# A change to a kernel

A Trainium2 kernel in raw Bass. Each change is traced through the code before it is run; then its result is given, and at the end why.

## The inputs

From the reference program:

~~~python
kernel_name = 'mk_prb_d1_jaxref_r4_0d889c'
_drawn_inputs = setup_inputs
def setup_inputs(seed: int=0):
    np.random.seed(seed)
    _w = jnp.asarray
    def _L0_attn_setup():
        import jax, jax.numpy as jnp
        import numpy as np
        B, S, E, H = (2, 512, 512, 16)
        NOPE, ROPE, VD = (128, 64, 128)
        QH = NOPE + ROPE
        LORA = 128
        ROPE_THETA = 10000.0
        EPS = 1e-06
        def _rope(xp, cos, sin):
            d2 = xp.shape[-1] // 2
            x1, x2 = (xp[..., :d2], xp[..., d2:])
            return jnp.concatenate([x1 * cos - x2 * sin, x2 * cos + x1 * sin], axis=-1)
        key = jax.random.key(seed)
        ks = jax.random.split(key, 5)
        sd = lambda n: 1.0 / np.sqrt(n)
        return {'x': jax.random.normal(ks[0], (B, S, E), jnp.float32), 'wq': jax.random.normal(ks[1], (E, H * QH), jnp.float32) * sd(E), 'wkv_a': jax.random.normal(ks[2], (E, LORA + ROPE), jnp.float32) * sd(E), 'wkv_b': jax.random.normal(ks[3], (LORA, H * (NOPE + VD)), jnp.float32) * sd(LORA), 'wo': jax.random.normal(ks[4], (H * VD, E), jnp.float32) * sd(H * VD), 'kv_norm_scale': jnp.ones((LORA,), jnp.float32)}
    _L0_attn_in = _L0_attn_setup()
    def _L0_ffn_setup():
        import math
        import jax, jax.numpy as jnp
        import numpy as np
        DIM = 512
        RANK = 8
        B, T = (4, 1024)
        def _orthogonal(key, n):
            a = jax.random.normal(key, (n, n), dtype=jnp.float32)
            q, r = jnp.linalg.qr(a)
            q = q * jnp.sign(jnp.diagonal(r))[None, :]
            return q
        key = jax.random.key(seed)
        kx, kf = jax.random.split(key)
        x = jax.random.normal(kx, (B, T, DIM), dtype=jnp.float32)
        fkeys = jax.random.split(kf, RANK)
        factors = jnp.stack([_orthogonal(fkeys[r], DIM) * (r + 1) ** (-0.5) for r in range(RANK)])
        bias = jnp.zeros((DIM,), dtype=jnp.float32)
        return {'x': x, 'factors': factors, 'bias': bias}
    _L0_ffn_in = _L0_ffn_setup()
    _d = {'L0_attn_x': _L0_attn_in['x'], 'L0_attn_wq': _L0_attn_in['wq'], 'L0_attn_wkv_a': _L0_attn_in['wkv_a'], 'L0_attn_wkv_b': _L0_attn_in['wkv_b'], 'L0_attn_wo': _L0_attn_in['wo'], 'L0_attn_kv_norm_scale': _L0_attn_in['kv_norm_scale'], 'L0_ffn_factors': _L0_ffn_in['factors'], 'L0_ffn_bias': _L0_ffn_in['bias']}
    _x0 = _d['L0_attn_x']
    _d['L0_attn_x'] = jax.random.normal(jax.random.fold_in(jax.random.key(seed), 1), (1, 2048, 512), dtype=_x0.dtype)
    del _x0
    return _d
def setup_inputs(seed=0):
    import zlib
    import numpy as np
    out = dict(_drawn_inputs(seed))
    spreads = {'L0_attn_kv_norm_scale': (1.0, 0.2), 'L0_ffn_bias': (0.0, 0.1)}
    factors = {}
    for name, (base, spread) in spreads.items():
        noise = np.random.default_rng([zlib.crc32(name.encode()), seed]).standard_normal(out[name].shape)
        drawn = base * np.exp(spread * noise) if base else spread * noise
        out[name] = jnp.asarray(drawn.astype(out[name].dtype))
    for name, factor in factors.items():
        out[name] = (out[name] * factor).astype(out[name].dtype)
    return out
~~~

## The kernel

This version passes the check below. Parts that the changes do not touch are left out, as marked.

~~~python
from contextlib import ExitStack
import numpy as np
import concourse.bass as bass
from concourse import mybir
F32, F32R = mybir.dt.float32, mybir.dt.float32r
F16, BF16 = mybir.dt.float16, mybir.dt.bfloat16
ALU = mybir.AluOpType
ACT = mybir.ActivationFunctionType
AX_X = mybir.AxisListType.X
P = 128
S, E, H = 2048, 512, 16
NOPE, ROPE, VD, LORA, RANK = 128, 64, 128, 128, 8
QH, HALF = NOPE + ROPE, ROPE // 2
CH = 512
NT, NC, KE, QT = S // P, S // CH, E // P, CH // P
NP = NT // 2
SCALE = QH ** -0.5
# ... lines 18 to 23 stand in the diff
I32 = mybir.dt.int32
NF = RANK * KE
ORDER = (3, 2, 1, 0)
NU = NC * H
FFN = tuple(range(NT // 2, NT)) + tuple(range(QT, 2 * QT)) + tuple(range(QT))
SBANKS, OB, MB = 4, 4, 5
MBANKS = 3
NEX, NST = 4, 8
def chunk(i):
    return ORDER[i // H]
def pieces(c, r):
    w = [CH] * c + [(r + 1) * P]
    if c and r == 0:
        w[c - 1:] = [CH - P, 2 * P]
    return [(sum(w[:p]), n) for p, n in enumerate(w)]
FIRST = [sum(QT * (chunk(m) + 1) for m in range(i)) for i in range(NU + 1)]
# ... lines 40 to 45 stand in the diff
def pe_at(e):
    return (e - 1, 0) if e % H == 0 else (e - 2, 3)
def value_tiles(i, r):
    if not 1 <= i <= NU:
# ... lines 50 to 54 left out
def fills(i, r):
    out = []
    if r == 0:
# ... lines 58 to 71 stand in the diff
            out.append(("sqf", 0))
        if i // H == NC - 1 and i + 1 < NU and (i + 1) % H:
            out.append(("parts", i + 1))
# ... lines 75 to 79 left out
    if r == 1:
        if i % 2 == 0 and i + 2 < H:
            out += [("nrm", i + 2), ("wpe", i + 2)]
        if i == 0:
# ... lines 84 to 90 stand in the diff
        if i % 2 and i + 3 < H:
            out.append(("sqp", i + 3))
    if r == 2 and i % 2 == 0 and i + 2 < H:
        out.append(("wpe_low", i + 2))
# ... lines 95 to 99 left out
    if r == 2:
        if 1 <= i <= H:
            out.append(("wvo", i - 1))
        if i + 2 < H:
            out.append(("wabs", i + 2))
        if i + 1 < NU and (i + 1) % H == 0:
            out.append(("parts", i + 1))
# ... lines 107 to 112 stand in the diff
            out.append(("sv", i + 3))
    if i == 0:
        out += [("bias", n) for n in range(2 * QT) if min((n + 1) // 3, 2) == r]
    for k in range(2, NC):
# ... lines 117 to 123 stand in the diff
        if t < NT:
# ... lines 125 to 136 stand in the diff
            pre.append(("pe", 0))
        if t == NT + 2:
            pre.append(("q", 0))
    body = [k for i in range(NU + 2) for r in range(QT) for k in fills(i, r) if k[0] in IN_BANKS]
    return pre, body
def build(nc, x, wq, wkv_a, wkv_b, wo, kvs, factors, bias, rope_t, rope_n, out):
    ctx = ExitStack()
    with ctx:
        def sb(name, shape, dt):
            return ctx.enter_context(nc.sbuf_tensor(name, shape, dt))
# ... lines 147 to 152 left out
        xT = sb("xT", [P, 2, KE, CH], F16)
        acc = sb("acc", [P, 2, QT, E], F32)
        st = sb("st", [P, NST, QT, 2, P], F16)
        ex = sb("ex", [P, NEX, CH], F32)
# ... lines 157 to 178 stand in the diff
        rot = sb("rot", [P, 2, CH], F32)
        junk = sb("junk", [P, CH], BF16)
# ... lines 181 to 184 left out
        tsum = sb("tsum", [P, 2, QT], F32)
        rden = sb("rden", [P, 2, QT], F32)
        ident = sb("ident", [P, P], F32)
        cmask = sb("cmask", [P, CH], BF16)
        eps = sb("eps", [P, 3], F32)
# ... lines 190 to 195 left out
        ps = ctx.enter_context(nc.psum_tensor("ps", [P, 8, CH], F32))
        q = sb("q", [P, 2, 3, CH], F16)
        with ExitStack() as stage_one:
            bias_sb = stage_one.enter_context(nc.sbuf_tensor("bias_all", [P, E], F32))
            ropen = stage_one.enter_context(nc.sbuf_tensor("ropen", [P, NT, 3, HALF], F32))
# ... lines 201 to 208 stand in the diff
            fsum, fland = [region[:, 1, n, :, :, :].rearrange("p a k n -> p (a k n)").bitcast(F32).rearrange(
                "p (k n) -> p k n", k=KE) for n in range(2)]
        pT = sb("pT", [P, 2, 2 * NT, CH], F16)
        acc_st = st[:, :, :, :, :].rearrange("p s t a n -> p (s t a n)").bitcast(F32).rearrange(
            "p (c t n) -> p c t n", c=2, t=QT)
        wa_f = vH[:, :, :].rearrange("p t n -> p (t n)").bitcast(F32)[:, 0:KE * QH].rearrange(
            "p (k n) -> p k n", k=KE)
# ... lines 216 to 236 stand in the diff
        names += [f"d_pT{n}" for n in range(NST)]
        z = {n: ctx.enter_context(nc.semaphore("s_" + n)) for n in names}
# ... lines 239 to 244 left out
        def f(ap):
            return ap.bitcast(F32)
        def bank(key):
            return ps[:, bank_of[use[key]], :]
        def by4(ap):
            return ap.rearrange("p (k n) -> p k n", k=KE)
# ... lines 251 to 271 left out
        def kv_cols(m):
            return slice(0 if m < H else P, 2 * P if m >= 3 else P)
        block = ctx.enter_context(nc.Block())
        @block.tensor
        def _(e):
            def three(o, a, b, first=True, last=True):
                e.matmul(o, a[0], b[0], start=first, stop=False)
                e.matmul(o, a[0], b[1], start=False, stop=False)
                return e.matmul(o, a[1], b[0], start=False, stop=last)
# ... lines 281 to 288 left out
            def wq_transpose(h):
                b = free_bank(("tq", h))
                e.wait_ge(z[f"d_wq{h % 2}"], 16 * (h // 2 + 1))
                for k4 in range(KE):
                    ins = e.transpose(b[:, k4 * P:(k4 + 1) * P], wsq[:, h % 2, k4, :], ident[:, :])
                ins.then_inc(z["p_tq"], 1)
            def kv_transpose(m):
                b = free_bank(("tkv", m))
                if m < H:
                    e.wait_ge(z["g_sk"], m // 2 + 1)
                    ins = e.transpose(b[:, 0:P], wsk[:, m % 2, :], ident[:, :])
                if m >= 3:
                    e.wait_ge(z["g_sv"], m - 2)
                    ins = e.transpose(b[:, P:2 * P], wsv[:, :], ident[:, :])
                ins.then_inc(z["p_tkv"], 1)
            def norm(key, ready, columns):
                b = free_bank(key)
                for name in ready:
                    e.wait_ge(z[name], count(key))
                e.matmul(b[:, 0:columns.shape[-1]], ones[:, :], columns, start=True, stop=True).then_inc(
                    z["p_" + key[0]], 1)
            def w_abs(h):
                b = free_bank(("wabs", h))
                e.wait_ge(z["v_tq"], h + 1)
                e.wait_ge(z["v_tkv"], h + 1)
                for k4 in range(KE):
                    cols = slice(k4 * P, (k4 + 1) * P)
                    ins = three(b[:, cols], [wX[:, a, cols] for a in range(2)], [wKV[:, a, 0:P] for a in range(2)])
# ... lines 317 to 323 stand in the diff
            def transpose_x(t):
                b = free_bank(("xt", t))
                e.wait_ge(z["a_xn"], t + 1)
                for k4 in range(KE):
                    ins = e.transpose(b[:, k4 * P:(k4 + 1) * P], xn[:, t % 2, k4 * P:(k4 + 1) * P], ident[:, :])
                ins.then_inc(z["p_xt"], 1)
            def latent_product(t):
# ... lines 331 to 336 left out
                for k4 in range(KE):
                    ins = three(latent_bank(t // 2)[:, t % 2, :], [x_tile(t, a)[:, k4, :] for a in range(2)],
# ... lines 339 to 403 left out
            def values(i, part):
# ... lines 405 to 408 left out
                elif part.start == 0:
                    last = [k for k, b in zip(pre_uses, bank_of) if b == OB][-1]
                    e.wait_ge(z["v_" + last[0]], count(last))
                    e.wait_ge(z["v_vL"], NP)
                for j in part:
# ... lines 414 to 418 left out
                    ins = three(ps[:, OB, n0:], [vH[:, j, :], vL[:, j, :]],
                                [pT[:, i % 2, 2 * j + a, n0:] for a in range(2)], j == 0, j == tiles - 1)
                if part.stop == tiles:
                    ins.then_inc(z["p_pv"], 1)
            def head_output(n):
                i, t = divmod(n, QT)
                b = free_bank(("out", n))
# ... lines 426 to 435 stand in the diff
                elif kind == "pe":
                    q_rope(n)
                elif kind == "pv":
# ... lines 439 to 447 left out
                elif kind == "wabs":
                    w_abs(n)
                elif kind == "ffn":
                    ffn(n)
                elif kind == "nrm":
# ... lines 453 to 458 stand in the diff
                if t < NT:
# ... lines 460 to 472 stand in the diff
                    q_rope(0)
# ... lines 474 to 485 left out
        def _(e):
            def normalize(t):
# ... lines 488 to 490 left out
                e.activation(xn[:, t % 2, :], x_in(t), ACT.Identity, bias=rstd[:, 2, t:t + 1],
                             scale=rstd[:, 1, t:t + 1]).then_inc(z["a_xn"], 1)
# ... lines 493 to 535 left out
            def squares(kind, i):
                w, at, total, load, loads = {
# ... lines 538 to 548 left out
            def factor_squares():
                e.wait_ge(z["g_fac"], NF - KE)
                for kind in ("sqp", "sq0", "sq1", "sqk"):
                    e.wait_ge(z["a_" + kind], 2)
                square_sum(fsum.rearrange("p k n -> p (k n)"), 0, nrf[:, :]).then_inc(z["a_sqf"], 1)
            def w_pe(i):
                e.wait_ge(z["v_tau"], i // 2 + 1)
                if i:
# ... lines 557 to 569 stand in the diff
            def rope_parts(i):
                e.wait_ge(z["g_rot"], i // 2 + 1)
                if i >= 2:
                    e.wait_ge(z["p_s"], FIRST[i - 1])
                e.activation(q[:, i % 2, 2, :], rot[:, 0, :], ACT.Copy).then_inc(z["a_parts"], 1)
            def exps(i, r, p):
# ... lines 576 to 583 left out
                e.activation(ex[:, n % NEX, 0:keys], s_bank(n)[:, 0:keys], ACT.Exp,
                             bias=nm[:, (i * QT + r) % 4:(i * QT + r) % 4 + 1], scale=scales[:, pair(i), 2:3],
                             accum_out=ssum[:, i % 2, r, p:p + 1]).then_inc(z["a_exp"], 1)
            def high_parts(i, r, p):
# ... lines 588 to 592 left out
                e.activation(stage(n, keys)[:, :, 0, :], ex[:, n % NEX, 0:keys].rearrange("p (t n) -> p t n", n=P),
                             ACT.Copy).then_inc(z["a_pH"], 1)
            def read_output(i):
# ... lines 596 to 602 stand in the diff
                elif kind == "parts":
                    rope_parts(n)
                elif kind == "pv":
# ... lines 606 to 609 left out
                elif kind == "wpe":
                    w_pe(n)
                elif kind == "nf":
# ... lines 613 to 618 stand in the diff
                e.wait_ge(z["v_fsc"], 1)
                e.activation(ff[:, 0, :, :], fsum, ACT.Identity, bias=eps[:, 2:3], scale=fsc[:, 1:2]).then_inc(
                    z["a_ff"], 1)
            e.wait_ge(z["g_zero"], 1)
            e.activation(ssq[:, 0, 0:1], eps[:, 0:1], ACT.Sqrt, bias=eps[:, 0:1])
            e.wait_ge(z["g_const"], 1)
# ... lines 625 to 665 left out
            for i in range(NU + 2):
                for r in range(QT):
                    last = chunk(i) if i < NU else -1
                    for p in range(last + 1):
                        exps(i, r, p)
                        if p:
# ... lines 672 to 683 stand in the diff
            def norm_stats(p2):
                e.wait_ge(z[f"d_x{p2 % 2}"], 16 * (p2 // 2 + 1))
                for t in range(2 * p2, 2 * p2 + 2):
                    ins = e.bn_stats(stats[:, t, :], x_in(t))
                ins.then_inc(z["v_bn"], 1)
                e.wait_ge(z["v_bn"], p2 + 1)
                for t in range(2 * p2, 2 * p2 + 2):
                    ins = e.bn_aggr(mv[:, t, :], stats[:, t, :])
# ... lines 692 to 699 left out
            def root(y, n):
                return e.tensor_scalar(y.bitcast(I32), n.bitcast(I32), -0.5, ROOT, ALU.mult, ALU.add)
            def fourth_root(y, n):
                return e.tensor_scalar(y.bitcast(I32), n.bitcast(I32), 0.25, FOURTH, ALU.mult, ALU.add)
            def row_powers(i):
# ... lines 705 to 710 left out
                e.tensor_tensor(nrm[:, 3:4], rows[:, 1:2], rows[:, 1:2], ALU.mult).then_inc(z["v_r8"], 1)
            def scale_pair(i):
                t, sc = tot[:, i // 2, :], scales[:, i // 2, :]
                b = bank(("nrm", i))
                e.wait_ge(z["p_nrm"], i // 2 + 1)
                e.tensor_reduce(t[:, 0:1], b[:, 0:3], AX_X, ALU.add)
                e.tensor_tensor(t[:, 1:2], b[:, 3:4], tiny[:, :], ALU.max).then_inc(z["v_nrm"], 1)
# ... lines 718 to 736 stand in the diff
                e.wait_ge(z["v_na"], 1)
                e.tensor_scalar(lat[:, 4:5], lat[:, 0:1], (KS / RS) ** 2, None, ALU.mult)
                root(lat[:, 3:4], lat[:, 0:1]).then_inc(z["v_aroot"], 1)
# ... lines 740 to 744 left out
            def scale_factors():
                e.wait_ge(z["p_nf"], 1)
                e.tensor_tensor(fsc[:, 1:2], bank(("nf", 0))[:, 0:1], tiny[:, :], ALU.max).then_inc(z["v_nf"], 1)
# ... lines 748 to 754 left out
                e.wait_ge(z["a_ff"], 1)
                e.scalar_tensor_tensor(out=ff[:, 1, :, :], in0=fsum, scalar=fsc[:, 1:2], in1=ff[:, 0, :, :],
                                       op0=ALU.mult, op1=ALU.subtract).then_inc(z["v_ff"], 1)
            def wq_transpose(h):
                b = bank(("tq", h))
# ... lines 760 to 800 stand in the diff
                    z["v_xt"], 1)
            def latent(p2):
# ... lines 803 to 814 left out
                for a in range(2):
                    ins = e.tensor_tensor(ktmp[:, :, a, :], halves[:, :, 1 - a, :], ropen[:, ts, 1 + a, :], ALU.mult)
                ins.then_inc(z["v_kva"], 1)
                e.wait_ge(z["v_kva"], p2 + 1)
                for d in (1, 0):
                    ins = e.tensor_tensor(turned[:, :, :, d, :], turned[:, :, :, 0, :], ktmp, ALU.add)
# ... lines 821 to 839 left out
                e.scalar_tensor_tensor(out=a, in0=bank(("ffn", n)), scalar=fsc[:, 2:3], in1=a, op0=ALU.mult,
                                       op1=ALU.add).then_inc(z["v_ffn"], 1)
# ... lines 842 to 854 left out
                e.tensor_tensor(rot[ROPE:P, 1, :], b[0:ROPE, :], tab[ROPE:P, 1, :], ALU.mult).then_inc(z["v_pe"], 1)
# ... lines 856 to 868 left out
            def row_max(i, r):
# ... lines 870 to 879 left out
                if i < H and r == 0:
                    e.wait_ge(z["v_scale"], i // 2 + 1)
                e.scalar_tensor_tensor(out=nm[:, R % 4:R % 4 + 1], in0=m, scalar=scales[:, pair(i), 3:4], in1=head[:, 0:1],
                                       op0=ALU.mult, op1=ALU.add).then_inc(z["v_nm"], 1)
            def denominators(i):
                c = chunk(i)
                s = ssum[:, i % 2, :, 0:c + 1]
# ... lines 887 to 896 stand in the diff
                a = acc[:, k % 2, t, :]
                if i % H == 0 and k >= 2:
                    e.wait_ge(z["g_bias"], k * QT + t + 1)
# ... lines 900 to 907 left out
            def fill(kind, n):
# ... lines 909 to 926 left out
                elif kind == "ffn":
                    ffn(n)
                elif kind == "r8":
# ... lines 930 to 935 stand in the diff
            norm_scale(0)
            norm_stats(1)
            norm_scale(1)
            for t in range(NT + 4):
# ... lines 940 to 946 left out
                if t == 1:
                    e.wait_ge(z["a_wa"], 1)
                    e.scalar_tensor_tensor(out=wa[:, 1, :, :], in0=wa_f, scalar=lat[:, 0:1], in1=wa[:, 0, :, :],
                                           op0=ALU.mult, op1=ALU.subtract).then_inc(z["v_wa"], 1)
                if t == 4:
# ... lines 952 to 964 stand in the diff
                    w_pe(0)
# ... lines 966 to 987 left out
        def _(e):
# ... lines 989 to 998 left out
                e.tensor_tensor(fsum[:, k4, :], fsum[:, k4, :], fland[:, n, :], ALU.add).then_inc(z["g_fac"], 1)
# ... lines 1000 to 1008 left out
                e.tensor_tensor(a, a, biasb if n < 2 * QT else wso[:, :], ALU.add).then_inc(z["g_bias"], 1)
            def scale_keys(i):
# ... lines 1011 to 1014 left out
                e.tensor_tensor(w, w, scl[:, 0:1].broadcast_to([P, 2 * P]), ALU.mult).then_inc(z["g_sk"], 1)
            def scale_values(m):
                e.wait_ge(z["v_scl"], 1)
# ... lines 1018 to 1027 stand in the diff
            def rope_parts(i):
                e.wait_ge(z["a_parts"], i + 1)
                if i == 0:
                    e.wait_ge(z["g_rot"], 1)
# ... lines 1032 to 1067 left out
            for i in range(NU + 1):
                for r in range(QT):
# ... lines 1070 to 1072 left out
                    for kind, n in fills(i, r):
                        if kind == "sk":
# ... lines 1075 to 1082 stand in the diff
                            rope_parts(n)
                        elif kind == "bias":
                            add_bias(n)
        @block.sync
        def _(e):
# ... lines 1088 to 1101 left out
            def load_wk(m):
                if m >= 2:
                    e.wait_ge(z["p_tkv"], m - 1)
                    e.wait_ge(z["a_sqk"], m // 2)
                e.dma_start(wsk[:, m % 2, :], wkv_b[:, m * 2 * P:m * 2 * P + P]).then_inc(z[f"d_wk{m % 2}"], 16)
            def load_wv(m):
                if m > 3:
                    e.wait_ge(z["p_tkv"], m)
# ... lines 1110 to 1116 stand in the diff
                    e.wait_ge(z["v_wpe"], i // 2)
                for half in range(2):
                    for b in range(2):
                        at, src = (2 * half + b) * HALF, (i + b) * QH + NOPE + half * HALF
                        e.dma_start(wsp[:, :, at:at + HALF], wqv[:, :, src:src + HALF]).then_inc(z["d_wp"], 16)
            def load_factor(i):
# ... lines 1123 to 1128 left out
                if i >= KE + 4:
                    e.wait_ge(z["g_fac"], i - KE - 3)
                e.dma_start(fland[:, n, :], src).then_inc(z[f"d_f{n}"], 16)
            def load_table(c):
                e.dma_start(tab[:, :, :], rope_t[:, :, c * CH:(c + 1) * CH]).then_inc(z["d_tab"], 16)
            def store_abs(h):
                e.wait_ge(z["v_wabs"], h + 1)
# ... lines 1136 to 1142 stand in the diff
            def load_abs(i):
                if i < H + 2:
                    e.wait_ge(z[f"d_sA{i % 2}"], 16 * (H // 2))
                e.wait_ge(z["p_q"], i - 1)
                e.dma_start(wA[:, i % 2, :, :], wA_d[i % H]).then_inc(z[f"d_lA{i % 2}"], 16)
            def load_vo(i):
# ... lines 1149 to 1155 stand in the diff
                e.wait_ge(z["p_pe"], i // 2)
                e.dma_start(wP[:, :, :], wP_d[i % H // 2]).then_inc(z["d_lP"], 16)
# ... lines 1158 to 1230 left out
            for i in range(NU + 2):
                k, h = divmod(i, H)
                for r in range(QT):
# ... lines 1234 to 1262 left out
                    if r == 1 and h == H - 3 and k + 1 < NC:
                        e.wait_ge(z["v_pe"], (k + 1) * H // 2)
                        load_table(ORDER[k + 1])
                    if r == 0 and h == H - 2 and k + 1 < NC:
                        load_chunk(k + 1)
# ... lines 1268 to 1274 stand in the diff
                    if h == 1 and k >= 1:
# ... lines 1276 to 1302 left out
    ins = [nc.dram_tensor(n + "_in", a.shape, F32, kind="ExternalInput").ap() for n, a in arrays.items()]
# ... lines 1304 to 1307 left out
~~~

## The check

Each version is built for the chip and then run in the instruction-level simulator with its race detector on. The run must end, and the outputs must be finite and agree with the reference within bounds. A version can fail by a data race, a semaphore race, a deadlock, NaN or inf, wrong values, a read of memory that it has not written, or a refusal by the build. The simulator fills memory that was never written with NaN and refuses most reads of bytes that still belong to an earlier tile. The race detector takes semaphore waits and drains, with what follows from them, as order. Queue order serves between TensorE's matmuls and transposes, except in the row-tile case below; on another engine it does not order a compute instruction's write after an earlier compute instruction's read, whatever the distance. It also counts as data races, when nothing orders them, two engines on one PSUM bank and 32-partition quadrant, reads included; two matmuls from different row tiles of one tiling mode into one bank and quadrant; and two Pool instructions in which different Q7 cores both read or both write the same 16 partitions, the cores being counted from each operand's start partition. A wait on an engine's compute instruction covers its earlier compute instructions. Most reads of SBUF or PSUM bytes last written under another tensor's name are refused, padding included.

## Change 1, to the kernel above

~~~diff
--- before.py
+++ after.py
@@ -18,6 +18,7 @@
 NEG = -1.0e30
 XS, VS, KS, WS, PS, BACK = 2.0 ** 10, 2.0 ** 12, 2.0 ** 8, 2.0 ** 15, 2.0 ** 15, 2.0 ** -14
 RS = XS * WS * BACK
+LOW = 2.0 ** 11
 HEADROOM = float(np.log(PS))
 TINY = 1.0e-30
 ROOT, FOURTH = float(0x5F3759DF), float(0x2FA00000)
@@ -40,6 +41,8 @@
 PIECES = FIRST[NU]
 def piece(i, r, p):
     return FIRST[i] + r * (chunk(i) + 1) + p
+def shrink(c):
+    return 2.0 ** -(24 + (0, 1, 2, 2)[c])
 def rows_done(R):
     i, r = divmod(R, QT)
     return piece(i, r, chunk(i)) + 1
@@ -58,14 +61,14 @@
         if i + 1 < NU:
             out.append(("q", i + 1))
         if 1 <= i <= H:
-            out += [("wo", i - 1), ("wo_low", i - 1)]
+            out.append(("sqv", i - 1))
     if i == NU - 1:
         out += [("out", (i - 2) * QT + t) for t in range(QT) if r == 3]
     elif 2 <= i:
         out.append(("out", (i - 2) * QT + r))
     if r == 0:
-        if i + 2 <= H + 2:
-            out.append(("tkv", i + 2))
+        if 1 <= i <= H:
+            out.append(("nv", i - 1))
         if i % 2 == 0 and i + 2 < H:
             out += [("sqk", i + 2), ("r8", i + 2)]
         if i == 0:
@@ -84,7 +87,11 @@
             out.append(("nf", 0))
         if i + 2 < H:
             out.append(("tq", i + 2))
-        if 1 <= i <= NU:
+        if i + 2 <= H + 2:
+            out.append(("tkv", i + 2))
+        if 1 <= i <= H:
+            out += [("wo", i - 1), ("wo_low", i - 1)]
+        if H <= i <= NU:
             out.append(("den", i - 1))
         if i // H < NC - 1 and i + 1 < NU and (i + 1) % H:
             out.append(("parts", i + 1))
@@ -107,6 +114,12 @@
         if i % 2 and i + 3 < H:
             out.append(("sq0", i + 3))
     if r == 3:
+        if 1 <= i < H:
+            out.append(("den", i - 1))
+        if 1 <= i <= H:
+            out.append(("ws", i - 1))
+        if i < H:
+            out.append(("sqo", i))
         if i % 2 and i + 3 < H:
             out += [("sk", i + 3), ("sq1", i + 3)]
         if 4 <= i + 3 <= H + 2:
@@ -117,7 +130,7 @@
         if i == k * H + 1:
             out.append(("bias", k * QT + r))
     return out
-IN_BANKS = ("q", "pe", "tkv", "wvo", "tq", "wabs", "out", "ffn", "nrm", "nf")
+IN_BANKS = ("q", "pe", "tkv", "wvo", "tq", "wabs", "out", "ffn", "nrm", "nf", "nv")
 def bank_order():
     pre = []
     for t in range(NT + 4):
@@ -125,12 +138,12 @@
             pre.append(("xt", t))
         if t == 0:
             pre.append(("na", 0))
-        if t in (5, 9):
-            pre += [("tq", t // 4 - 1), ("tkv", t // 4 - 1)]
         if t == 7:
             pre.append(("nrm", 0))
         if t in (8, 11):
-            pre.append(("wabs", t // 3 - 2))
+            pre += [("tq", t // 3 - 2), ("tkv", t // 3 - 2)]
+        if t in (10, 13):
+            pre.append(("wabs", t // 3 - 3))
         if t % 2 == 1 and 0 <= t // 2 - 2 < NP:
             pre.append(("kT", t // 2 - 2))
         if t == NT + 1:
@@ -157,22 +170,28 @@
         wA = sb("wA", [P, 2, 2, E], F16)
         wP = sb("wP", [P, 2, E], F16)
         wa = sb("wa", [P, 2, KE, QH], F16)
-        wX = sb("wX", [P, 2, E], F32R)
-        wKV = sb("wKV", [P, 2, 2 * P], F32R)
+        wX = sb("wX", [P, 2, E], F16)
+        wKV = sb("wKV", [P, 2, 2 * P], F16)
         wsq = sb("wsq", [P, 2, KE, P], F32)
         wso = sb("wso", [P, E], F32)
         wsp = sb("wsp", [P, KE, P], F32)
         wsk = sb("wsk", [P, 2, P], F32)
         wsv = sb("wsv", [P, P], F32)
         sqr = sb("sqr", [P, KE * CH], BF16)
+        sqs = sb("sqs", [P, E + P], BF16)
         nrm = sb("nrm", [P, 4], F32)
         rows = sb("rows", [P, 2], F32)
         nra = sb("nra", [P, 1], F32)
         nrf = sb("nrf", [P, 1], F32)
         lat = sb("lat", [P, 5], F32)
         fsc = sb("fsc", [P, 4], F32)
-        tot = sb("tot", [P, H // 2, 6], F32)
-        scales = sb("scales", [P, H // 2, 4], F32)
+        tot = sb("tot", [P, H // 2, 8], F32)
+        scales = sb("scales", [P, H // 2, 5], F32)
+        nv = sb("nv", [P, 2], F32)
+        vtot = sb("vtot", [P, H, 6], F32)
+        vsc = sb("vsc", [P, H, 3], F32)
+        rtmp = sb("rtmp", [P, 2, QT], F32)
+        oS = sb("oS", [P, CH], F32)
         ones = sb("ones", [P, P], F32)
         tiny = sb("tiny", [P, 1], F32)
         tab = sb("tab", [P, 2, CH], F32)
@@ -201,8 +220,9 @@
             kt_sb = stage_one.enter_context(nc.sbuf_tensor("kt", [P, 2, 2, 2 * P], F32))
             biasb = bias_sb[:, :]
             kt = [kt_sb[:, n, :, :] for n in range(2)]
-        wV = sb("wV", [P, 2, 2, E], F32R)
-        oT = sb("oT", [P, 2, CH], F32R)
+        wV = sb("wV", [P, 2, 3, E], F16)
+        oT = sb("oT", [P, 2, CH], F16)
+        gap = sb("gap", [P, E], F32)
         with nc.sbuf_tensor("early", [P, 2, 4, 2, KE, CH], F16) as region:
             early = [region[:, 0, 0, :, :, :], region[:, 0, 1, :, :, :], region[:, 1, 3, :, :, :]]
             ff = region[:, 1, 2, :, :, :]
@@ -216,21 +236,22 @@
         xn = rot
         ktmp = junk[:, 2 * P:4 * P].bitcast(F32).rearrange("p (t a n) -> p t a n", t=2, a=2)
         wA_d = nc.dram_tensor("w_abs", [H, P, 2, E], F16).ap()
-        wV_d = nc.dram_tensor("w_vo", [H, P, 2, E], F32).ap()
+        wV_d = nc.dram_tensor("w_vo", [H, P, 3, E], F16).ap()
         wP_d = nc.dram_tensor("w_pe", [H // 2, P, 2, E], F16).ap()
         xT_d = nc.dram_tensor("x_t", [NC - 1, P, 2 * KE, CH], F16).ap()
         ff_d = nc.dram_tensor("f_sum", [P, 2 * KE, CH], F16).ap()
         names = [
             "p_tq", "p_tkv", "p_wabs", "p_wvo", "p_xt", "p_kva", "p_kT", "p_ffn", "p_pe", "p_q", "p_out",
-            "p_s", "p_pv", "p_na", "p_nf", "p_nrm",
-            "a_sqa", "a_sqp", "a_sq0", "a_sq1", "a_sqk", "a_sqf", "a_wa", "a_sd", "a_xn", "a_xt", "a_sq", "a_rms", "a_kk", "a_vH", "a_kT", "a_ff", "a_wpe", "a_wo",
+            "p_s", "p_pv", "p_na", "p_nf", "p_nrm", "p_nv",
+            "a_sqv", "a_sqo", "a_ws", "a_oS", "a_sqa", "a_sqp", "a_sq0", "a_sq1", "a_sqk", "a_sqf", "a_wa", "a_sd", "a_xn", "a_xt", "a_sq", "a_rms", "a_kk", "a_vH", "a_kT", "a_ff", "a_wpe", "a_wo",
             "a_q", "a_parts", "a_o", "a_exp", "a_pH",
             "v_wa", "v_bn", "v_var", "v_rstd", "v_nmr", "v_xt", "v_rr", "v_kva", "v_kk", "v_vL",
             "v_kT", "v_ff", "v_scl", "v_na", "v_aroot", "v_froot", "v_lat", "v_nf", "v_fsc", "v_r4", "v_r8", "v_nrm",
+            "v_nv", "v_vroot", "v_vw", "v_vinv", "v_vsc", "v_w2", "v_rd",
             "v_fourth", "v_prod", "v_root", "v_inv", "v_tau", "v_scale", "v_tq_hi", "v_tq", "v_tkv_hi", "v_tkv", "v_wabs_hi", "v_wabs", "v_wvo_hi",
-            "v_wvo", "v_wpe", "v_q", "v_pe",
+            "v_wvo", "v_wpe", "v_wo", "v_q", "v_pe",
             "v_rm", "v_nm", "v_ffn", "v_ts", "v_den", "v_o", "v_out", "v_max",
-            "g_zero", "g_const", "g_sk", "g_sv", "g_wo", "g_fac", "g_bias", "g_rot", "g_parts", "g_pL",
+            "g_zero", "g_const", "g_sk", "g_sv", "g_fac", "g_bias", "g_rot", "g_parts", "g_pL",
             "d_wq0", "d_wq1", "d_wo", "d_wp", "d_wk0", "d_wk1", "d_wv", "d_scl", "d_tab", "d_x0", "d_x1", "d_w", "d_wa", "d_bias",
             "d_ropen", "d_f0", "d_f1", "d_f2", "d_f3", "d_xTs", "d_ffs", "d_ff", "d_bias2", "d_acc", "d_xT", "d_out",
             "d_sA0", "d_sA1", "d_sV0", "d_sV1", "d_sP", "d_lA0", "d_lA1", "d_lV0", "d_lV1", "d_lP"]
@@ -317,7 +338,7 @@
                 ins.then_inc(z["p_wabs"], 1)
             def w_vo(h):
                 b = free_bank(("wvo", h))
-                e.wait_ge(z["g_wo"], h + 1)
+                e.wait_ge(z["v_wo"], h + 1)
                 e.wait_ge(z["v_tkv"], h + 4)
                 three(b, [wKV[:, a, P:2 * P] for a in range(2)], [wV[:, h % 2, a, :] for a in range(2)]).then_inc(
                     z["p_wvo"], 1)
@@ -426,10 +447,13 @@
                 e.wait_ge(z["v_o"], i + 1)
                 if i < H:
                     e.wait_ge(z["v_wvo"], i + 1)
+                    e.wait_ge(z["a_ws"], i + 1)
                 else:
                     e.wait_ge(z[f"d_lV{i % 2}"], 16 * ((i - H) // 2 + 1))
-                three(b, [oT[:, a, t * P:(t + 1) * P] for a in range(2)],
-                      [wV[:, i % 2, a, :] for a in range(2)]).then_inc(z["p_out"], 1)
+                o = [oT[:, a, t * P:(t + 1) * P] for a in range(2)]
+                e.matmul(b, o[0], wV[:, i % 2, 0, :], start=True, stop=False)
+                e.matmul(b, o[0], wV[:, i % 2, 1, :], start=False, stop=False)
+                e.matmul(b, o[1], wV[:, i % 2, 2, :], start=False, stop=True).then_inc(z["p_out"], 1)
             def fill(kind, n):
                 if kind == "q":
                     q_latent(n)
@@ -453,6 +477,8 @@
                     norm((kind, n), ("a_sqp", "a_sq0", "a_sq1", "v_r8"), nrm[:, :])
                 elif kind == "nf":
                     norm((kind, n), ("a_sqf",), nrf[:, :])
+                elif kind == "nv":
+                    norm((kind, n), ("a_sqv", "a_sqo"), nv[:, :])
             e.wait_ge(z["g_const"], 1)
             for t in range(NT + 4):
                 p = t // 2
@@ -460,13 +486,13 @@
                     transpose_x(t)
                 if t == 0:
                     norm(("na", 0), ("a_sqa",), nra[:, :])
-                if t in (5, 9):
-                    wq_transpose(t // 4 - 1)
-                    kv_transpose(t // 4 - 1)
                 if t == 7:
                     norm(("nrm", 0), ("a_sqp", "a_sq0", "a_sq1", "v_r8"), nrm[:, :])
                 if t in (8, 11):
-                    w_abs(t // 3 - 2)
+                    wq_transpose(t // 3 - 2)
+                    kv_transpose(t // 3 - 2)
+                if t in (10, 13):
+                    w_abs(t // 3 - 3)
                 if t % 2 == 1 and 0 <= p - 2 < NP:
                     keys(p - 2)
                 if t == NT + 1:
@@ -557,13 +583,28 @@
                     e.wait_ge(z["p_pe"], i // 2)
                     e.wait_ge(z["d_sP"], 16 * (i // 2))
                 e.activation(by4(wP[:, 0, :]), wsp[:, :, :], ACT.Identity, bias=eps[:, 2:3],
-                             scale=scales[:, i // 2, 1:2]).then_inc(z["a_wpe"], 1)
+                             scale=scales[:, i // 2, 4:5]).then_inc(z["a_wpe"], 1)
             def w_o(h):
                 e.wait_ge(z["d_wo"], 16 * (h + 1))
                 if h >= 2:
                     e.wait_ge(z["p_out"], (h - 1) * QT)
                     e.wait_ge(z[f"d_sV{h % 2}"], 16 * (h // 2))
-                e.activation(wV[:, h % 2, 0, :], wso[:, :], ACT.Copy).then_inc(z["a_wo"], 1)
+                e.wait_ge(z["v_vw"], h + 1)
+                e.activation(wV[:, h % 2, 0, :], wso[:, :], ACT.Identity, bias=eps[:, 2:3],
+                             scale=vsc[:, h, 1:2]).then_inc(z["a_wo"], 1)
+            def value_squares(kind, h):
+                w, at, n, load, loads = {"sqo": (wso[:, :], 0, E, "d_wo", 16),
+                                         "sqv": (wsv[:, :], E, P, "g_sv", 1)}[kind]
+                e.wait_ge(z[load], loads * (h + 1))
+                if h:
+                    e.wait_ge(z["p_nv"], h)
+                    e.wait_ge(z["a_" + kind], h)
+                at0 = 0 if kind == "sqv" else 1
+                e.activation(sqs[:, at:at + n], w, ACT.Square, accum_out=nv[:, at0:at0 + 1]).then_inc(
+                    z["a_" + kind], 1)
+            def w_vo_small(h):
+                e.wait_ge(z["v_wvo_hi"], h + 1)
+                e.activation(wV[:, h % 2, 2, :], wV[:, h % 2, 0, :], ACT.Copy, scale=1.0 / LOW).then_inc(z["a_ws"], 1)
             def q_latent(i):
                 e.wait_ge(z["p_q"], i + 1)
                 e.activation(q[:, i % 2, 0, :], bank(("q", i)), ACT.Copy, scale=BACK).then_inc(z["a_q"], 1)
@@ -596,7 +637,10 @@
                 e.wait_ge(z["p_pv"], i + 1)
                 if i:
                     e.wait_ge(z["p_out"], i * QT)
-                e.activation(oT[:, 0, :], ps[:, OB, :], ACT.Copy).then_inc(z["a_o"], 1)
+                    e.wait_ge(z["v_o"], i)
+                e.activation(oT[:, 0, :], ps[:, OB, :], ACT.Copy, scale=shrink(chunk(i))).then_inc(z["a_o"], 1)
+                e.wait_ge(z["a_o"], i + 1)
+                e.activation(oS[:, :], oT[:, 0, :], ACT.Copy, scale=LOW).then_inc(z["a_oS"], 1)
             def fill(kind, n):
                 if kind == "q":
                     q_latent(n)
@@ -613,6 +657,10 @@
                     factors_high()
                 elif kind in ("sqp", "sq0", "sq1", "sqk"):
                     squares(kind, n)
+                elif kind in ("sqo", "sqv"):
+                    value_squares(kind, n)
+                elif kind == "ws":
+                    w_vo_small(n)
                 elif kind == "sqf":
                     factor_squares()
             def factors_high():
@@ -672,12 +720,12 @@
                             high_parts(i, r, p - 1)
                         if p == 2 and r < 2:
                             for kind, n in fills(i, r):
-                                if kind in ("q", "wo", "parts"):
+                                if kind in ("q", "wo", "parts", "sqv"):
                                     fill(kind, n)
                     if last >= 0:
                         high_parts(i, r, last)
                     for kind, n in fills(i, r):
-                        if last < 2 or r >= 2 or kind not in ("q", "wo", "parts"):
+                        if last < 2 or r >= 2 or kind not in ("q", "wo", "parts", "sqv"):
                             fill(kind, n)
         @block.vector
         def _(e):
@@ -718,19 +766,32 @@
                 e.wait_ge(z["v_nrm"], i // 2 + 1)
                 fourth_root(t[:, 2:3], t[:, 1:2]).then_inc(z["v_fourth"], 1)
                 e.wait_ge(z["v_fourth"], i // 2 + 1)
-                e.scalar_tensor_tensor(out=t[:, 3:4], in0=t[:, 2:3], scalar=lat[:, 4:5], in1=t[:, 0:1], op0=ALU.add,
-                                       op1=ALU.mult).then_inc(z["v_prod"], 1)
+                e.tensor_tensor(t[:, 1:2], t[:, 2:3], lat[:, 4:5], ALU.add).then_inc(z["v_prod"], 1)
                 e.wait_ge(z["v_prod"], i // 2 + 1)
-                root(t[:, 4:5], t[:, 3:4]).then_inc(z["v_root"], 1)
+                root(t[:, 3:5], t[:, 0:2]).then_inc(z["v_root"], 1)
                 e.wait_ge(z["v_root"], i // 2 + 1)
-                e.reciprocal(t[:, 5:6], t[:, 4:5]).then_inc(z["v_inv"], 1)
-                e.tensor_scalar(sc[:, 0:1], t[:, 4:5], WS, None, ALU.mult)
-                e.scalar_tensor_tensor(out=sc[:, 1:2], in0=t[:, 4:5], scalar=WS * KS / RS, in1=lat[:, 2:3],
+                e.tensor_tensor(t[:, 5:6], t[:, 3:4], t[:, 4:5], ALU.mult)
+                e.tensor_scalar(sc[:, 0:2], t[:, 3:5], WS, None, ALU.mult).then_inc(z["v_w2"], 1)
+                e.wait_ge(z["v_w2"], i // 2 + 1)
+                e.reciprocal(t[:, 6:7], t[:, 5:6]).then_inc(z["v_inv"], 1)
+                e.scalar_tensor_tensor(out=sc[:, 4:5], in0=t[:, 5:6], scalar=WS * KS / RS, in1=lat[:, 2:3],
                                        op0=ALU.mult, op1=ALU.mult).then_inc(z["v_tau"], 1)
                 e.wait_ge(z["v_inv"], i // 2 + 1)
                 c = SCALE / (WS * XS * BACK * KS)
-                e.tensor_scalar(sc[:, 2:3], t[:, 5:6], c, None, ALU.mult)
-                e.tensor_scalar(sc[:, 3:4], t[:, 5:6], -c, None, ALU.mult).then_inc(z["v_scale"], 1)
+                e.tensor_scalar(sc[:, 2:3], t[:, 6:7], c, None, ALU.mult)
+                e.tensor_scalar(sc[:, 3:4], t[:, 6:7], -c, None, ALU.mult).then_inc(z["v_scale"], 1)
+            def scale_value(h):
+                t, sc = vtot[:, h, :], vsc[:, h, :]
+                e.wait_ge(z["p_nv"], h + 1)
+                e.tensor_tensor(t[:, 0:2], bank(("nv", h))[:, 0:2], tiny[:, :].broadcast_to([P, 2]), ALU.max).then_inc(
+                    z["v_nv"], 1)
+                e.wait_ge(z["v_nv"], h + 1)
+                root(t[:, 2:4], t[:, 0:2]).then_inc(z["v_vroot"], 1)
+                e.wait_ge(z["v_vroot"], h + 1)
+                e.tensor_tensor(t[:, 4:5], t[:, 2:3], t[:, 3:4], ALU.mult)
+                e.tensor_scalar(sc[:, 0:2], t[:, 2:4], WS, None, ALU.mult).then_inc(z["v_vw"], 1)
+                e.wait_ge(z["v_vw"], h + 1)
+                e.reciprocal(sc[:, 2:3], t[:, 4:5]).then_inc(z["v_vsc"], 1)
             def scale_latent():
                 e.wait_ge(z["p_na"], 1)
                 e.tensor_tensor(lat[:, 0:1], bank(("na", 0))[:, 0:1], tiny[:, :], ALU.max).then_inc(z["v_na"], 1)
@@ -760,41 +821,58 @@
                 e.wait_ge(z["p_tq"], h + 1)
                 if h:
                     e.wait_ge(z["p_wabs"], h)
-                e.tensor_copy(wX[:, 0, :], b).then_inc(z["v_tq_hi"], 1)
+                e.wait_ge(z["v_w2"], h // 2 + 1)
+                size = scales[:, h // 2, 0:1]
+                e.tensor_scalar(wX[:, 0, :], b, size, None, ALU.mult).then_inc(z["v_tq_hi"], 1)
                 e.wait_ge(z["v_tq_hi"], h + 1)
-                e.tensor_tensor(wX[:, 1, :], b, f(wX[:, 0, :]), ALU.subtract).then_inc(z["v_tq"], 1)
+                e.scalar_tensor_tensor(out=wX[:, 1, :], in0=b, scalar=size, in1=wX[:, 0, :], op0=ALU.mult,
+                                       op1=ALU.subtract).then_inc(z["v_tq"], 1)
             def kv_transpose(m):
-                cols = kv_cols(m)
-                b = bank(("tkv", m))[:, cols]
+                b = bank(("tkv", m))
+                parts = []
+                if m < H:
+                    e.wait_ge(z["v_w2"], m // 2 + 1)
+                    parts.append((slice(0, P), scales[:, m // 2, 1:2]))
+                if m >= 3:
+                    e.wait_ge(z["v_vw"], m - 2)
+                    parts.append((slice(P, 2 * P), vsc[:, m - 3, 0:1]))
                 e.wait_ge(z["p_tkv"], m + 1)
                 if m:
                     e.wait_ge(z["p_wabs"], min(m, H))
                 if m > 3:
                     e.wait_ge(z["p_wvo"], m - 3)
-                e.tensor_copy(wKV[:, 0, cols], b).then_inc(z["v_tkv_hi"], 1)
+                for cols, size in parts:
+                    ins = e.tensor_scalar(wKV[:, 0, cols], b[:, cols], size, None, ALU.mult)
+                ins.then_inc(z["v_tkv_hi"], 1)
                 e.wait_ge(z["v_tkv_hi"], m + 1)
-                e.tensor_tensor(wKV[:, 1, cols], b, f(wKV[:, 0, cols]), ALU.subtract).then_inc(z["v_tkv"], 1)
+                for cols, size in parts:
+                    ins = e.scalar_tensor_tensor(out=wKV[:, 1, cols], in0=b[:, cols], scalar=size,
+                                                 in1=wKV[:, 0, cols], op0=ALU.mult, op1=ALU.subtract)
+                ins.then_inc(z["v_tkv"], 1)
             def w_abs(h):
                 b = bank(("wabs", h))
                 e.wait_ge(z["p_wabs"], h + 1)
                 if h >= 2:
                     e.wait_ge(z[f"d_sA{h % 2}"], 16 * (h // 2))
-                e.wait_ge(z["v_tau"], h // 2 + 1)
-                tau = scales[:, h // 2, 0:1]
-                e.tensor_scalar(wA[:, h % 2, 0, :], b, tau, None, ALU.mult).then_inc(z["v_wabs_hi"], 1)
+                e.tensor_scalar(wA[:, h % 2, 0, :], b, 1.0 / WS, None, ALU.mult).then_inc(z["v_wabs_hi"], 1)
                 e.wait_ge(z["v_wabs_hi"], h + 1)
-                e.scalar_tensor_tensor(out=wA[:, h % 2, 1, :], in0=b, scalar=tau, in1=wA[:, h % 2, 0, :],
+                e.scalar_tensor_tensor(out=wA[:, h % 2, 1, :], in0=b, scalar=1.0 / WS, in1=wA[:, h % 2, 0, :],
                                        op0=ALU.mult, op1=ALU.subtract).then_inc(z["v_wabs"], 1)
             def w_pe(i):
                 e.wait_ge(z["a_wpe"], i // 2 + 1)
-                e.scalar_tensor_tensor(out=by4(wP[:, 1, :]), in0=wsp[:, :, :], scalar=scales[:, i // 2, 1:2],
+                e.scalar_tensor_tensor(out=by4(wP[:, 1, :]), in0=wsp[:, :, :], scalar=scales[:, i // 2, 4:5],
                                        in1=by4(wP[:, 0, :]), op0=ALU.mult, op1=ALU.subtract).then_inc(z["v_wpe"], 1)
             def w_vo(h):
                 b = bank(("wvo", h))
                 e.wait_ge(z["p_wvo"], h + 1)
-                e.tensor_copy(wV[:, h % 2, 0, :], b).then_inc(z["v_wvo_hi"], 1)
+                e.tensor_scalar(wV[:, h % 2, 0, :], b, 1.0 / WS, None, ALU.mult).then_inc(z["v_wvo_hi"], 1)
                 e.wait_ge(z["v_wvo_hi"], h + 1)
-                e.tensor_tensor(wV[:, h % 2, 1, :], b, f(wV[:, h % 2, 0, :]), ALU.subtract).then_inc(z["v_wvo"], 1)
+                e.scalar_tensor_tensor(out=wV[:, h % 2, 1, :], in0=b, scalar=1.0 / WS, in1=wV[:, h % 2, 0, :],
+                                       op0=ALU.mult, op1=ALU.subtract).then_inc(z["v_wvo"], 1)
+            def w_o(h):
+                e.wait_ge(z["a_wo"], h + 1)
+                e.scalar_tensor_tensor(out=wV[:, h % 2, 1, :], in0=wso[:, :], scalar=vsc[:, h, 1:2],
+                                       in1=wV[:, h % 2, 0, :], op0=ALU.mult, op1=ALU.subtract).then_inc(z["v_wo"], 1)
             def transpose_x(t):
                 e.wait_ge(z["a_xt"], t + 1)
                 e.tensor_tensor(x_tile(t, 1), by4(bank(("xt", t))), x_tile(t, 0), ALU.subtract).then_inc(
@@ -887,10 +965,17 @@
                 e.wait_ge(z["a_exp"], FIRST[i + 1])
                 e.tensor_reduce(tsum[:, i % 2, :], s, AX_X, ALU.add).then_inc(z["v_ts"], 1)
                 e.wait_ge(z["v_ts"], i + 1)
-                e.reciprocal(rden[:, i % 2, :], tsum[:, i % 2, :]).then_inc(z["v_den"], 1)
+                e.reciprocal(rtmp[:, i % 2, :], tsum[:, i % 2, :]).then_inc(z["v_rd"], 1)
+                e.wait_ge(z["v_rd"], i + 1)
+                if i < H:
+                    e.wait_ge(z["v_vsc"], i + 1)
+                e.scalar_tensor_tensor(out=rden[:, i % 2, :], in0=rtmp[:, i % 2, :], scalar=1.0 / (WS * shrink(c)),
+                                       in1=vsc[:, i % H, 2:3].broadcast_to([P, QT]), op0=ALU.mult,
+                                       op1=ALU.mult).then_inc(z["v_den"], 1)
             def read_output(i):
-                e.wait_ge(z["a_o"], i + 1)
-                e.tensor_tensor(oT[:, 1, :], ps[:, OB, :], f(oT[:, 0, :]), ALU.subtract).then_inc(z["v_o"], 1)
+                e.wait_ge(z["a_oS"], i + 1)
+                e.scalar_tensor_tensor(out=oT[:, 1, :], in0=ps[:, OB, :], scalar=LOW * shrink(chunk(i)), in1=oS[:, :],
+                                       op0=ALU.mult, op1=ALU.subtract).then_inc(z["v_o"], 1)
             def head_output(n):
                 i, t = divmod(n, QT)
                 k = i // H
@@ -930,6 +1015,10 @@
                     row_powers(n)
                 elif kind == "nrm":
                     scale_pair(n)
+                elif kind == "nv":
+                    scale_value(n)
+                elif kind == "wo_low":
+                    w_o(n)
                 elif kind == "nf":
                     scale_factors()
             norm_stats(0)
@@ -952,13 +1041,13 @@
                     e.wait_ge(z["d_scl"], 16)
                     e.tensor_scalar(scl[:, 1:2], scl[:, 0:1], 1.0 / VS, None, ALU.mult).then_inc(z["v_scl"], 1)
                     row_powers(0)
-                if t in (5, 9):
-                    wq_transpose(t // 4 - 1)
-                    kv_transpose(t // 4 - 1)
                 if t == 7:
                     scale_pair(0)
                 if t in (8, 11):
-                    w_abs(t // 3 - 2)
+                    wq_transpose(t // 3 - 2)
+                    kv_transpose(t // 3 - 2)
+                if t in (10, 13):
+                    w_abs(t // 3 - 3)
                 if t % 2 == 0 and 0 <= p - 2 < NP:
                     value_parts(p - 2)
                 if t == 13:
@@ -1018,10 +1107,6 @@
                 e.wait_ge(z["d_wv"], 16 * (m - 2))
                 e.tensor_tensor(wsv[:, :], wsv[:, :], scl[:, 1:2].broadcast_to([P, P]), ALU.mult).then_inc(
                     z["g_sv"], 1)
-            def w_o(h):
-                e.wait_ge(z["a_wo"], h + 1)
-                e.tensor_tensor(wV[:, h % 2, 1, :], wso[:, :], f(wV[:, h % 2, 0, :]), ALU.subtract).then_inc(
-                    z["g_wo"], 1)
             def q_rope(i):
                 e.wait_ge(z["v_pe"], i // 2 + 1)
                 e.tensor_tensor(rot[:, 0, :], rot[:, 0, :], rot[:, 1, :], ALU.add).then_inc(z["g_rot"], 1)
@@ -1075,8 +1160,6 @@
                             scale_keys(n)
                         elif kind == "sv":
                             scale_values(n)
-                        elif kind == "wo_low":
-                            w_o(n)
                         elif kind == "pe":
                             q_rope(n)
                         elif kind == "parts":
@@ -1110,7 +1193,7 @@
                 e.dma_start(wsv[:, :], wkv_b[:, (m - 3) * 2 * P + P:(m - 2) * 2 * P]).then_inc(z["d_wv"], 16)
             def load_wo(h):
                 if h:
-                    e.wait_ge(z["g_wo"], h)
+                    e.wait_ge(z["v_wo"], h)
                 e.dma_start(wso[:, :], wo[h * VD:(h + 1) * VD, :]).then_inc(z["d_wo"], 16)
             def load_wp(i):
                 if i:
@@ -1136,7 +1219,8 @@
                 e.dma_start(wA_d[h], wA[:, h % 2, :, :]).then_inc(z[f"d_sA{h % 2}"], 16)
             def store_vo(h):
                 e.wait_ge(z["v_wvo"], h + 1)
-                e.dma_start(wV_d[h], f(wV[:, h % 2, :, :])).then_inc(z[f"d_sV{h % 2}"], 16)
+                e.wait_ge(z["a_ws"], h + 1)
+                e.dma_start(wV_d[h], wV[:, h % 2, :, :]).then_inc(z[f"d_sV{h % 2}"], 16)
             def store_pe(i):
                 e.wait_ge(z["v_wpe"], i // 2 + 1)
                 e.dma_start(wP_d[i // 2], wP[:, :, :]).then_inc(z["d_sP"], 16)
@@ -1149,7 +1233,7 @@
                 if i < H + 2:
                     e.wait_ge(z[f"d_sV{i % 2}"], 16 * (H // 2))
                 e.wait_ge(z["p_out"], (i - 1) * QT)
-                e.dma_start(f(wV[:, i % 2, :, :]), wV_d[i % H]).then_inc(z[f"d_lV{i % 2}"], 16)
+                e.dma_start(wV[:, i % 2, :, :], wV_d[i % H]).then_inc(z[f"d_lV{i % 2}"], 16)
             def load_pe(i):
                 if i == H:
                     e.wait_ge(z["d_sP"], 16 * (H // 2))
@@ -1268,7 +1352,7 @@
                     if r == 3 and h == 4 and 2 <= k + 1 < NC:
                         load_residual(k + 1)
                     if r == 0 and i == H + 1:
-                        e.wait_ge(z["g_wo"], H)
+                        e.wait_ge(z["v_wo"], H)
                         load_bias(wso[:, :], "d_bias2")
                     if r == 3 and i == 2 * H + 1:
                         load_factors()
~~~

### Trace

1. The diff, in order.
 - Constants: `LOW`, `shrink(c)`.
 - `fills`: `sqv`, `nv` at r 0; `tkv`, `wo`, `wo_low` at r 1; `den` at r 3 for i < H; `ws`, `sqo` at r 3.
 - Bank order: `nv` added; early `tq`/`tkv` at t 8 and 11, `wabs` at t 10 and 13.
 - SBUF: `wX`, `wKV`, `wV`, `oT` become F16; `wV` gets three planes; `sqs`, `nv`, `vtot`, `vsc`, `rtmp`, `oS`, `gap` are new.
 - Semaphores: `p_nv`, `a_sqv`, `a_sqo`, `a_ws`, `a_oS`, `v_nv`, `v_vroot`, `v_vw`, `v_vinv`, `v_vsc`, `v_w2`, `v_rd`, `v_wo`; `g_wo` goes.
 - PE: `w_vo` waits `v_wo`; output product uses three planes; `nv` norm.
 - ACT: scaled `w_o`, `value_squares`, `w_vo_small`, `oS`.
 - DVE: two-root `scale_pair`, `scale_value`, scaled splits, `w_o`, new `denominators`, `read_output`.
 - Pool: `w_o` removed. Sync: `v_wo`, `a_ws` waits, no bitcasts on `wV`.

2. Ranges. `wX` is element × 2^15 / Frobenius norm, at most about 2^15, below the F16 limit. The `wvo` bank holds WS²·t2·t3·W and the reader multiplies by 1/WS, leaving WS·t2·t3·W. `rden` is 1/tsum × 1/(WS·shrink) × 1/(t2·t3), which undoes it. With 512 keys, 2^15 · 2^9 · 2^12 · 11.3 · 2^-24 is about 2^15.5, so `oT` fits; the other chunks grow by no more than their shrink. `oT[1]` is the residual × 2^11 and meets plane 2, which is plane 0 / 2^11. The algebra balances.

3. Pair scale: is `v_w2` produced before `tq` needs it? For i = 0, r 1 lists `nrm` 2, then `tq` 2 needing `v_w2` ≥ 2, which `scale_pair(2)` gives. For i = 1, `tq` 3 needs 2 again. In the prologue `nrm` 0 is at t 7 and `tq` 0 at t 8. Each precedes its use.

4. `wsv`: could `load_wv(m)` overwrite it under `sqv`? It waits `p_tkv` ≥ m. For i = 1, PE runs `nv` 0 at r 0, waiting on `a_sqv`, before `tkv` 3 at r 1; that transpose brings `p_tkv` to 4, on which `load_wv(4)` waits. The move of `tkv` orders the read. (The body of `count` is left out.)

5. `wso` and `wV`. `load_wo(h+1)` waits `v_wo` ≥ h+1; `w_o` on DVE waits `a_wo`, which follows `sqo(h)` on ACT. Plane 0 is rewritten by DVE after `p_wvo`, whose matmul waited `v_wo`. Plane 2 of head h follows `w_o(h)`'s waits on `p_out` ≥ (h-1)·4 and `d_sV`. `store_vo` waits `v_wvo` and `a_ws`. These accesses are ordered.

6. `oS`, `oT`. ACT waits `v_o` ≥ i before rewriting `oT[0]`, and the DVE reader waits `a_oS`. Both engines read bank OB, but DVE's `a_oS` wait covers ACT's earlier read. `nv` is rewritten after `p_nv` ≥ h. On DVE, `rden` is written after `v_ts` and `v_rd` waits that cover earlier DVE reads. No open access here.

7. Operand legality: `scale_value` and the splits take one PSUM tensor each, with SBUF for the other; F16 outputs go to SBUF. The Trainium skill's PSUM page allows one PSUM tensor input to a VectorE instruction. These operands are legal.

8. SBUF layout. The stage-one buffers are `bias_all` 512·4 = 2048 bytes, `ropen` 16·3·32·4 = 6144, `kt` 2·2·256·4 = 4096: 12288 bytes per partition. Their `with` ends before `wV` is allocated, so `wV` and its followers take those bytes again. Before the change `wV` was 2·2·512·4 = 8192 and `oT` 2·512·4 = 4096: also 12288. `early` therefore began exactly where `kt` ended.

9. Does `gap` keep that? Now `wV` is 2·3·512·2 = 6144, `oT` 2·512·2 = 2048, `gap` 512·4 = 2048: 10240. `early` begins 2048 bytes lower. `kt` spans 8192 to 12288, and `kt[1]` spans 10240 to 12288. The first 2048 bytes of `region` now lie on all of `kt[1]`. Those bytes are `region[:, 0, 0, 0, 0:2, :]`: the high parts of x, k4 0 and 1, for the chunk in `early[0]`.

10. Are the two live together? `early` holds transposed x while the t loop runs; `kt` is the latent work buffer in that same loop, indexed by two. `biasb`, `kt` and `early` keep their views after the stack closes, so the overlap of `wV` with stage one was deliberate: `wV` is first written in the main loop. `early` has no such separation: `transpose_x` writes x tiles through t 15 while `latent` uses `kt`, odd pairs presumably in `kt[1]`. The choice of `x_tile` and most of `latent` are left out, but whichever chunk `early[0]` holds, odd pairs run from p 1 to p 7.

11. Does any printed line order them? Taking `early[0]` as chunk 0, ACT and DVE write tiles 0 to 3, PE reads them, and a DMA stores the chunk to `xT_d` under `d_xTs`. The pair 1 result goes to `kt[1]` after its product (`p_kva`), which orders the PE reads. No reason existed for the `kt` writer to wait on `d_xTs`, since the bytes were disjoint, and the diff adds no wait to `latent`. The DMA page states that data has landed only at the full semaphore count, so issue time gives no cover. For a later chunk, the x writes would meet the reads and writes of `kt[1]` just as unguarded.

12. Total space, by the tensors' own sizes: before `wV` the change is −3072 + 4040 = +968; after it, −2048. By these sizes the total shrinks by 1080 bytes, so the build should place everything. The build does not object to the overlap, since the stack released `kt`'s bytes.

13. Weighing: the value-path semaphores and scales close. The undersized `gap` puts `early[0]` over `kt[1]`, two buffers used at once by different engines and a DMA with no added wait. The forecast is a data race there first; a refused read of bytes last written under the other name, or corrupted x, would be the next sign of the same fault. The left-out body of `latent` keeps some doubt.

Verdict before the run: it fails with a data race (chance of passing: 14 in 100).

### Result

The version failed with a data race.

~~~text
RaceCondition: Single-core race (core 0)
READ(early) without proper synchronization with prior op WRITE(kt) which is DVE instruction #61, but this READ is only synchronized with DVE instructions through #33. The current op is SDMA packets on HWDGE queue of SP (qSPDynamicHW) engines 0,1,2,3,4,5,6,7,8,9,10,11,12,13,14,15 (#35 on engine 0).
Prior Instruction I-15918 : DVE TensorTensor out=[dt.float32@kt_set+640:[[1024, 128], [256, 2], [64, 2], [1, 32]]] in=[dt.float32@kt_set+640:[[1024, 128], [256, 2], [64, 2], [1, 32]], dt.float32@junk_set+128:[[256, 128], [1, 128]]] op=AluOpType.add  update:S[s_v_kk]++1
Current Instruction I-23182 :  SP DMACopy wait:S[s_v_xt]>=4 out=[dt.float16@x_t_set:[[4096, 128], [1, 4096]]] in=[dt.float16@early_set:[[32768, 128], [1, 4096]]] queue=qSPDynamicHW mode=Copy oob_is_err=True cce_op=AluOpType.bypass single_packet=False ant_dge_precooked=True  update:S[s_d_xTs]+=16
~~~

## Trying a fix

Steps 9 to 11 found it: `kt_set+640` lies in `kt[1]` (elements 512 to 1023), and the `x_t` store waits only `s_v_xt` ≥ 4. The repair tried here returns `early` to 12288; placing `oS` there restores the offset and needs less total space than doubling `gap`.

~~~diff
--- before.py
+++ after.py
@@ -192,5 +192,4 @@
         vsc = sb("vsc", [P, H, 3], F32)
         rtmp = sb("rtmp", [P, 2, QT], F32)
-        oS = sb("oS", [P, CH], F32)
         ones = sb("ones", [P, P], F32)
         tiny = sb("tiny", [P, 1], F32)
@@ -223,4 +222,5 @@
         wV = sb("wV", [P, 2, 3, E], F16)
         oT = sb("oT", [P, 2, CH], F16)
+        oS = sb("oS", [P, CH], F32)
         gap = sb("gap", [P, E], F32)
         with nc.sbuf_tensor("early", [P, 2, 4, 2, KE, CH], F16) as region:
~~~

The block becomes 6144 + 2048 + 2048 + 2048 = 12288 bytes, so `early` again starts after `kt`. Before `wV` the net growth of 968, by the tensors' own sizes, becomes a saving of 1080, so space should suffice. `oS` lands on `kt[0]`, where ACT wrote `oT[:, 0, :]` before the change, after `p_pv`, so that reuse should be ordered. What remains is a hidden fault: the unseen `count` for `nv`, changed waits, or numerical bounds. Chance of passing: 73 in 100.

The patched version passed the check.

The run bears out the layout cause: with `early` starting at 12288 again, no race is reported, and the outputs agree; the patched version was not run on a chip. The patch cures the overlap, adds no wait and gives up no part of the change. Doubling `gap` at its own line should also mend it, at 2048 bytes more in total, if the build has room for them. That `oS` on `kt[0]` is ordered rests partly on left-out lines; the check reported nothing there.

## Why change 1 failed

Two SBUF buffers with distinct bytes need no order between their users on account of those bytes; once they share bytes, the checker's data-race rule applies, and the architecture page of the Trainium skill calls unsynchronised concurrent access to the same memory a real hazard. Before the change the old `wV` and `oT` together filled the stage-one bytes exactly, and that alone kept the two buffers apart. A chip could be harmed (not run): stored x could hold latent values.

The trace in hindsight. The forecast was right. Steps 8 to 11 decided it, and they hold. Step 10 guessed ("odd pairs presumably in `kt[1]`") and step 11 took `early[0]` as chunk 0, with much of `latent` and `x_tile` left out; the message shows a write to `kt[1]`, though not the number of its pair, and a store of `early[0]` to the first chunk of `x_t` after a wait for four tiles. It also shows that this store has no cover against that write. The refused read that step 13 offered as the next sign was not reported; the patched version no longer has the overlap behind it. Its pass also bears out step 13's view that the value-path semaphores and scales close, as far as the check reaches.

To carry over. When buffers that reuse a closed stack's bytes change size, add up the bytes up to the next live buffer. Check that its start has not moved onto views of the closed stack that are still in use, or that waits order the two uses.
